# A change to a kernel

A Trainium2 kernel in raw Bass. Each change is traced through the code before it is run; then its result is given, and at the end why.

## The inputs

From the reference program:

~~~python
kernel_name = 'mk_macaron_d2_jaxref_r8_98b5f8'
~~~

The reference program's inputs, by name, type and shape:

~~~text
L0_attn_hidden_states: float32 [4, 512, 256]
L0_attn_Wq: float32 [3072, 256]
L0_attn_Wkva: float32 [128, 256]
L0_attn_kv_a_norm_weight: float32 [64]
L0_attn_Wkvb: float32 [4096, 64]
L0_attn_Wo: float32 [256, 2048]
L0_attn_cos: float32 [1, 64]
L0_attn_sin: float32 [1, 64]
L0_ffn_weight: float32 [256, 256]
L0_ffn_rram_variation: float32 [256, 256]
L1_attn_W_K: float32 [16, 128, 256]
L1_attn_W_Q: float32 [16, 128, 256]
L1_attn_W_V: float32 [16, 128, 256]
L1_attn_W_O: float32 [256, 2048]
L1_ffn_gate_weight: float32 [128, 256]
L1_ffn_gate_up_proj: float32 [48, 192, 256]
L1_ffn_down_proj: float32 [48, 256, 96]
L1_ffn_old_to_new: int32 [128]
~~~

## The kernel

This version passes the check below. Parts that the changes do not touch are left out, as marked.

~~~python
from contextlib import ExitStack
import numpy as np
import concourse.bass as bass
from concourse import mybir
F32 = mybir.dt.float32
F16 = mybir.dt.float16
BF16 = mybir.dt.bfloat16
I32 = mybir.dt.int32
U32 = mybir.dt.uint32
ALU = mybir.AluOpType
ACT = mybir.ActivationFunctionType
X = mybir.AxisListType.X
P = 128
T, D = 2048, 256
NT = T // P
S, B = 512, 4
TPB = S // P
KD = D // P
H = 16
NOPE, ROPE, LORA, DV = 128, 64, 64, 128
E_OLD, E, INTER, CAP, TOPK = 128, 48, 96, 96, 8
SLOTS = E * CAP
W_SCALE = 1024.0
P_SCALE = 4096.0
O_SCALE = 16.0
FREE = 1
Q_AT = {3: 0, 2: 512, 0: 896, 1: 1024}
K_AT = {0: 0, 1: 512, 3: 896, 2: 1024}
CAUSAL = 1280
def dyn(start, size):
    return bass.ds(start, size)
class Chain:
    def __init__(self, eng, done, start, per):
        self.eng, self.done, self.start, self.per, self.n = eng, done, start, per, 0
    def link(self, ins, spare=None):
        self.n += 1
        ins.then_inc(self.done, 1)
        self.eng.wait_ge(self.done, self.start + self.n)
        if spare is not None:
            self.eng.memset(spare, 0.0)
    def end(self):
        assert self.n == self.per, self.n
def prepare(nc, d, G, sem, sb, ps):
# ... lines 44 to 48 left out
    ZR = 12
    with ExitStack() as c, nc.Block("prepare") as block:
# ... lines 51 to 62 left out
        def _(sp):
            sp.dma_start(w[:, :, :], d["ffn_wT"].rearrange("(k p) o -> p k o", p=P)).then_inc(loaded_w, 16)
            sp.dma_start(rram[:, :, :], d["rramT"].rearrange("(k p) o -> p k o", p=P)).then_inc(loaded_w, 16)
            sp.dma_start(gate[:, :], d["gate_w"]).then_inc(loaded_g, 16)
            sp.dma_start(o2n_i[:, :], d["o2n"]).then_inc(loaded_g, 16)
            sp.dma_start(G["x"][:, :].rearrange("p (t d) -> p t d", d=D), d["x"].rearrange("(t p) d -> p t d", p=P)).then_inc(loaded_x, 16)
            sp.wait_ge(zero_ready, 1)
            for table in ("scratch_a", "scratch_b"):
                rows = d[table].rearrange("(a p r) d -> a p (r d)", p=P, r=ZR)
                for i in range(SLOTS // (P * ZR)):
                    sp.dma_start(rows[i], zero[:, :]).then_inc(scratch, 16)
            sp.wait_ge(scratch, 16 * 2 * SLOTS // (P * ZR))
            sp.wait_ge(loaded_x, 16)
        @block.gpsimd
        def _(pool):
            for t, v in ((G["ident"], 0.0), (G["ident_h"], 0.0), (G["ident_b"], 0.0), (G["mask_b"], 0.0),
                         (G["tri_b"], 1.0), (G["ones_b"], 1.0), (ones, 1.0)):
                pool.memset(t[:, :], v).then_inc(zeroed, 1)
            pool.wait_ge(zeroed, 7)
            for t in (G["ident"], G["ident_h"], G["ident_b"]):
                pool.affine_select(out=t[:, :], in_=t[:, :], compare_op=ALU.not_equal, fill=1.0, base=0,
                                   pattern=[[-1, P]], channel_multiplier=1).then_inc(consts, 1)
            pool.affine_select(out=G["mask_b"][:, :], in_=G["mask_b"][:, :], compare_op=ALU.is_ge, fill=-1e30,
                               base=0, pattern=[[-1, P]], channel_multiplier=1).then_inc(consts, 1)
            pool.affine_select(out=G["tri_b"][:, :], in_=G["tri_b"][:, :], compare_op=ALU.is_ge, fill=0.0,
                               base=0, pattern=[[1, P]], channel_multiplier=-1).then_inc(consts, 1)
            pool.iota(cols[:, :], pattern=[[1, E]], base=0, channel_multiplier=0,
                      allow_small_or_imprecise_dtypes=True).then_inc(consts, 1)
        @block.scalar
        def _(act):
            act.wait_ge(gate_mm, 1)
            act.activation(G["gate"][:, :, 0, :], gp[:, 0:KD, :], ACT.Copy, scale=W_SCALE).then_inc(gate_hi, 1)
        @block.tensor
        def _(pe):
            pe.wait_ge(picked, 1)
            for k in range(KD):
                pe.matmul(gp[:, k, :], gate[:, k * P:(k + 1) * P], sel[:, :], start=True, stop=True)
            pe.matmul(gp[:, KD, :], ones[:, :], sel[:, :], start=True, stop=True).then_inc(gate_mm, 1)
        @block.vector
        def _(dve):
            ch = Chain(dve, chain, 0, 10)
            dve.memset(zero[:, :], 0.0).then_inc(zero_ready, 1)
            dve.wait_ge(loaded_g, 32)
            dve.wait_ge(consts, 6)
            ch.link(dve.tensor_copy(o2n[:, :], o2n_i[:, :]))
            dve.tensor_scalar(sel[:, :], cols[:, :], o2n[:, 0:1], None, ALU.is_equal).then_inc(picked, 1)
            dve.wait_ge(loaded_w, 32)
            ch.link(dve.tensor_scalar(sign[:, :, :], w[:, :, :], 0.2, None, ALU.is_gt))
            ch.link(dve.scalar_tensor_tensor(sign[:, :, :], w[:, :, :], -0.2, sign[:, :, :], ALU.is_lt, ALU.subtract))
            ch.link(dve.scalar_tensor_tensor(w[:, :, :], sign[:, :, :], -0.6, rram[:, :, :], ALU.mult, ALU.add))
            for part in range(3):
                ch.link(dve.tensor_copy(G["ffn_w"][:, :, part, :], w[:, :, :]))
                if part < 2:
                    ch.link(dve.tensor_tensor(w[:, :, :], w[:, :, :], G["ffn_w"][:, :, part, :], ALU.subtract))
            dve.wait_ge(gate_hi, 1)
            dve.scalar_tensor_tensor(G["gate"][:, :, 1, :], gp[:, 0:KD, :], W_SCALE, G["gate"][:, :, 0, :],
                                     ALU.mult, ALU.subtract)
            ch.link(dve.tensor_scalar(G["absent"][:, :], gp[:, KD, :], 0.5, -3e38, ALU.is_lt, ALU.mult))
            ch.end()
def absorb(nc, d, G, sem, sb, ps):
# ... lines 123 to 127 left out
    HPB = 4
    with ExitStack() as c, nc.Block("absorb") as block:
# ... lines 130 to 143 left out
        def _(sp):
            sp.dma_start(cs[:, 0:1], d["cos"].rearrange("a r -> r a")).then_inc(loaded["rope"], 16)
            sp.dma_start(cs[:, 1:2], d["sin"].rearrange("a r -> r a")).then_inc(loaded["rope"], 16)
            sp.dma_start(kpe[:, :], d["kpe_w"]).then_inc(loaded["rope"], 16)
            sp.dma_start(kva[:, :, :], d["kvaT"].rearrange("(k p) l -> p k l", p=P)).then_inc(loaded["kva"], 16)
            sp.dma_start(G["c_norm"][:, :], d["c_norm"]).then_inc(loaded["kva"], 16)
            kvb = d["kvb"].rearrange("(h r) l -> r h l", r=NOPE + DV)
            sp.dma_start(wq[:, :, :], d["wq"].rearrange("(h r) i -> r h i", r=NOPE + ROPE)[0:NOPE]).then_inc(loaded["wq"], 16)
            sp.dma_start(wk[:, :, :], kvb[0:NOPE]).then_inc(loaded["wk"], 16)
            sp.dma_start(wpe[:, :, :], d["wpeT"].rearrange("(k p) q -> p k q", p=P)).then_inc(loaded["wpe"], 16)
            sp.dma_start(wv[:, :, :], kvb[NOPE:NOPE + DV]).then_inc(loaded["wv"], 16)
            sp.dma_start(wo[:, :, :], d["woT"].rearrange("(h r) o -> r h o", r=DV)).then_inc(loaded["wo"], 16)
        @block.gpsimd
        def _(pool):
            pool.memset(swap[:, :], 0.0).then_inc(swap0, 1)
            pool.wait_ge(swap0, 1)
            half = ROPE // 2
            pool.affine_select(out=swap[:, :], in_=swap[:, :], compare_op=ALU.not_equal, fill=-1.0, base=half,
                               pattern=[[-1, ROPE]], channel_multiplier=1).then_inc(swap0, 1)
            pool.wait_ge(swap0, 2)
            pool.affine_select(out=swap[:, :], in_=swap[:, :], compare_op=ALU.not_equal, fill=1.0, base=-half,
                               pattern=[[-1, ROPE]], channel_multiplier=1).then_inc(swap1, 1)
        @block.tensor
        def _(pe):
            pe.wait_ge(rot_made, 1)
            pe.matmul(rp[0:ROPE, 0, :], rot[:, :], rot[:, :], start=True, stop=True).then_inc(rot_mm, 1)
            pe.wait_ge(rot_sq, 1)
            for k in range(KD):
                last = pe.matmul(rp[:, 1 + k, :], kpe[:, k * P:(k + 1) * P], rr[:, :], start=True, stop=True)
            last.then_inc(pe_mm, 1)
            pe.wait_ge(loaded["wq"], 16)
            pe.wait_ge(loaded["wk"], 16)
            for g in range(H // HPB):
                for hh in range(HPB):
                    h = g * HPB + hh
                    for k in range(KD):
                        at = (k * HPB + hh) * LORA
                        last = pe.matmul(bank[g][:, at:at + LORA], wq[:, h, k * P:(k + 1) * P], wk[:, h, :],
                                         start=True, stop=True)
                last.then_inc(filled, 1)
            pe.wait_ge(loaded["wv"], 16)
            pe.wait_ge(loaded["wo"], 16)
            for g in range(H // 4):
                pe.wait_ge(done, g + 1)
                for hh in range(4):
                    h = g * 4 + hh
                    last = pe.matmul(bank[g][(hh % 2) * 64:(hh % 2) * 64 + 64, (hh // 2) * D:(hh // 2 + 1) * D],
                                     wv[:, h, :], wo[:, h, :], start=True, stop=True)
                last.then_inc(filled, 1)
        def nope(g, part):
            return q_w[:, :, part, g * HPB * P:(g + 1) * HPB * P].rearrange("p k (h c) -> p k h c", h=HPB)[:, :, :, 0:LORA]
        def rope(k, part):
            return q_w[:, k, part, :].rearrange("p (h c) -> p h c", h=H)[:, :, LORA:P]
        def raw_rope(k):
            return wpe[:, k, :].rearrange("p (h c) -> p h c", h=H)
        @block.scalar
        def _(act):
            act.wait_ge(loaded["wpe"], 16)
            for k in range(KD):
                act.activation(rope(k, 0), raw_rope(k), ACT.Copy, scale=W_SCALE)
            act.wait_ge(loaded["kva"], 32)
            act.activation(kv_w[:, :, 0, 0:LORA], kva[:, :, :], ACT.Copy, scale=W_SCALE)
            act.wait_ge(pe_mm, 1)
            act.activation(kv_w[:, :, 0, LORA:P], rp[:, 1:3, :], ACT.Copy, scale=W_SCALE).then_inc(high, 1)
            for g in range(H // HPB):
                act.wait_ge(filled, g + 1)
                for k in range(KD):
                    last = act.activation(nope(g, 0)[:, k], bank[g][:, k * 256:(k + 1) * 256].rearrange("p (h c) -> p h c", h=HPB),
                                          ACT.Copy, scale=W_SCALE)
                last.then_inc(high, 1)
            for g in range(H // 4):
                act.wait_ge(filled, 4 + g + 1)
                act.activation(vo_w[:, 2 * g:2 * g + 2, 0, :], bank[g][:, :].rearrange("p (a o) -> p a o", a=2),
                               ACT.Copy, scale=W_SCALE).then_inc(high, 1)
        @block.vector
        def _(dve):
            ch = Chain(dve, chain, 0, 2)
            dve.wait_ge(loaded["rope"], 48)
            dve.wait_ge(swap1, 1)
            ch.link(dve.tensor_scalar(rot[:, :], swap[:, :], cs[:, 1:2], None, ALU.mult))
            dve.scalar_tensor_tensor(rot[:, :], G["ident"][0:ROPE, 0:ROPE], cs[:, 0:1], rot[:, :],
                                     ALU.mult, ALU.add).then_inc(rot_made, 1)
            dve.wait_ge(rot_mm, 1)
            dve.tensor_copy(rr[:, :], rp[0:ROPE, 0, :]).then_inc(rot_sq, 1)
            dve.wait_ge(high, 1)
            for k in range(KD):
                dve.scalar_tensor_tensor(rope(k, 1), raw_rope(k), W_SCALE, rope(k, 0), ALU.mult, ALU.subtract)
            dve.scalar_tensor_tensor(kv_w[:, :, 1, 0:LORA], kva[:, :, :], W_SCALE, kv_w[:, :, 0, 0:LORA],
                                     ALU.mult, ALU.subtract)
            dve.scalar_tensor_tensor(kv_w[:, :, 1, LORA:P], rp[:, 1:3, :], W_SCALE, kv_w[:, :, 0, LORA:P],
                                     ALU.mult, ALU.subtract)
            for g in range(H // HPB):
                dve.wait_ge(high, g + 2)
                for k in range(KD):
                    last = dve.scalar_tensor_tensor(nope(g, 1)[:, k], bank[g][:, k * 256:(k + 1) * 256].rearrange("p (h c) -> p h c", h=HPB),
                                                    W_SCALE, nope(g, 0)[:, k], ALU.mult, ALU.subtract)
                last.then_inc(done, 1)
            for g in range(H // 4):
                dve.wait_ge(high, 4 + g + 2)
                last = dve.scalar_tensor_tensor(vo_w[:, 2 * g:2 * g + 2, 1, :], bank[g][:, :].rearrange("p (a o) -> p a o", a=2),
                                                W_SCALE, vo_w[:, 2 * g:2 * g + 2, 0, :], ALU.mult, ALU.subtract)
            ch.link(last)
            ch.end()
def tiles(nc, d, G, sem, sb, ps, tag, ffn=False, latent=False, route=False):
    def s(name, used=True):
        return sem(f"{tag}_{name}") if used else None
    W = TPB * D
# ... lines 251 to 263 left out
    LN_CHAIN, FFN_CHAIN = 2, 2
    with ExitStack() as c, nc.Block(f"tiles_{tag}") as block:
# ... lines 266 to 284 left out
        if route:
# ... lines 286 to 301 left out
            CHAIN = 20
        def h_of(g):
            return h[:, dyn(g * W, W)] if route else h[:, :]
        @block.gpsimd
        def _(pool):
            pool.memset(minus_half[:, :], -0.5).then_inc(consts, 1)
            if route:
                pool.iota(first_slot[:, :, :], pattern=[[0, TPB], [CAP, E]], base=0, channel_multiplier=0,
                          allow_small_or_imprecise_dtypes=True).then_inc(consts, 1)
            pool.wait_ge(consts, 1 + int(route))
            with pool.Fori(0, norms * B) as n:
                pool.wait_ge(stat_ready, n + 1)
                pool.tensor_tensor(rstd[:, :], var[:, :], minus_half[:, :], ALU.pow).then_inc(rstd_ready, 1)
            if route:
                for t in range(NT):
                    if t % TPB == 0:
                        pool.wait_ge(idx_ready, FREE + t // TPB + 1)
                    for k in range(TOPK):
                        at = t * TOPK + k
                        pool.indirect_dma_start(
                            out=d["scratch_a"], out_offset=bass.IndirectOffsetOnAxis(ap=G["slot"][:, at:at + 1], axis=0),
                            in_=h[:, t * D:(t + 1) * D], in_offset=None, bounds_check=SLOTS - 1,
                            oob_is_err=False).then_inc(scattered, 16)
                pool.wait_ge(scattered, 16 * NT * TOPK)
        @block.scalar
        def _(act):
            act.sem_inc(h_turned, FREE)
            if ffn:
                with act.Fori(0, B) as g:
                    act.wait_ge(q_turned, g + 1)
                    act.activation(qT[:, :, :], q_ps[:, :, :], ACT.Copy).then_inc(qT_ready, 1)
            with act.Fori(0, B) as g:
                act.wait_ge(h_ready, g + 1)
                act.wait_ge(h_turned, FREE + g)
                act.activation(h_parts[:, 0, :], h_of(g), ACT.Copy).then_inc(h_hi, 1)
                act.wait_ge(h_turned, FREE + g + 1)
                act.activation(hT[:, 0, :, dyn(g * S, S)], turn_ps[:, 0, :, :], ACT.Copy).then_inc(hT_a, 1)
            if latent:
                with act.Fori(0, B) as g:
                    act.wait_ge(c_ready, FREE + g + 1)
                    act.activation(G["c"][:, dyn(g * TPB, TPB), 0, :], ckv[:, :, :], ACT.Copy).then_inc(c_hi, 1)
                    act.wait_ge(k_turned, g + 1)
                    act.activation(G["kT"][:, :, dyn(g * S, S)], k_ps[:, :, :], ACT.Copy).then_inc(kT_ready, 1)
            if route:
                with act.Fori(0, B) as g:
                    act.wait_ge(top_ready, g + 1)
                    for j in range(TPB):
                        last = act.activation(prob[:, j, :], logit[:, j, :], ACT.Exp, bias=ntop[:, j:j + 1])
                    last.then_inc(e_ready, 1)
# ... lines 351 to 421 left out
        def _(dve):
            def layernorm(g, turn, done):
                ch = Chain(dve, chain, turn * LN_CHAIN, LN_CHAIN)
                for j in range(TPB):
# ... lines 426 to 429 left out
                ch.link(last)
                dve.tensor_scalar(var[:, :], mv[:, :, 1], 1e-5, None, ALU.add).then_inc(stat_ready, 1)
                dve.wait_ge(rstd_ready, turn + 1)
                for j in range(TPB):
                    at = j * D
# ... lines 435 to 439 left out
            if ffn:
                ffn_chain = s("ffn_chain")
                with dve.Fori(0, B) as g:
                    layernorm(g, g, ffn_chain)
                    dve.wait_ge(ffn_chain, g * FFN_CHAIN + 1)
                    dve.tensor_scalar(above[:, :], h_of(g), 0.33, None, ALU.is_gt).then_inc(ffn_chain, 1)
                    dve.wait_ge(ffn_chain, g * FFN_CHAIN + 2)
                    dve.scalar_tensor_tensor(q[:, dyn(g * W, W)], h_of(g), -0.33, above[:, :],
                                             ALU.is_lt, ALU.subtract).then_inc(q_ready, 1)
                with dve.Fori(0, B) as g:
                    dve.wait_ge(y_ready, g + 1)
                    dve.scalar_tensor_tensor(x[:, dyn(g * W, W)], y_ps[:, :], -0.25, x[:, dyn(g * W, W)],
                                             ALU.mult, ALU.add).then_inc(x_added, 1)
                dve.wait_ge(x_added, FREE + B)
            with dve.Fori(0, B) as g:
                layernorm(g, g + B * int(ffn), h_ready)
                dve.wait_ge(h_hi, g + 1)
                dve.wait_ge(h_ready, g + 1)
                dve.tensor_tensor(h_parts[:, 1, :], h_of(g), h_parts[:, 0, :], ALU.subtract).then_inc(h_lo, 1)
                dve.wait_ge(h_turned, FREE + g + 1)
                dve.tensor_copy(hT[:, 1, :, dyn(g * S, S)], turn_ps[:, 1, :, :]).then_inc(hT_v, 1)
            if latent:
                latent_chain = s("latent_chain")
                dve.sem_inc(c_lo, FREE)
                with dve.Fori(0, B) as g:
# ... lines 465 to 470 left out
                    ch.end()
                    dve.tensor_scalar(var[:, :], var[:, :], 1 / LORA, 1e-6, ALU.mult, ALU.add).then_inc(stat_ready, 1)
                    dve.wait_ge(rstd_ready, g + 1 + B * (1 + int(ffn)))
                    for j in range(TPB):
# ... lines 475 to 478 left out
                    dve.tensor_tensor(G["c"][:, dyn(g * TPB, TPB), 1, :], ckv[:, :, :],
                                      G["c"][:, dyn(g * TPB, TPB), 0, :], ALU.subtract).then_inc(c_lo, 1)
            if route:
                zeroed = s("sum_zeroed")
# ... lines 483 to 485 left out
                with dve.Fori(0, B) as g:
# ... lines 487 to 494 left out
                    ch.link(last)
                    dve.tensor_scalar(ntop[:, :], top[:, :, 0], -1.0, None, ALU.mult).then_inc(top_ready, 1)
                    ch.link(dve.tensor_scalar(edge[:, :], top[:, :, TOPK - 1], -1e38, None, ALU.max))
                    for j in range(TPB):
# ... lines 499 to 529 left out
                    dve.scalar_tensor_tensor(G["slot"][:, dyn(g * TPB * TOPK, TPB * TOPK)], flat, -1.0, late[:, :],
                                             ALU.add, ALU.add).then_inc(idx_ready, 1)
                    ch.end()
def experts(nc, d, G, sem, sb, ps, tag):
    def s(name):
        return sem(f"{tag}_{name}")
    EC = 4
    NCH = E // EC
    SW = 256
# ... lines 539 to 542 left out
    CHAIN = 3
    with ExitStack() as c, nc.Block(f"experts_{tag}") as block:
# ... lines 545 to 551 left out
        t_ps = ps("t_ps", [P, EC, SW], F32, c)
# ... lines 553 to 559 left out
        def _(sp):
            def load(n, par):
                for m in range(EC):
                    sp.dma_start(gu[par][:, m], gu_d[n, :, m]).then_inc(loaded[par], 16)
                sp.dma_start(dn[par][:, :, :], dn_d[n]).then_inc(loaded[par], 16)
                sp.dma_start(xs[par][:, :, :], xs_d[n]).then_inc(loaded[par], 16)
            load(0, 0)
            load(1, 1)
            for n in range(NCH):
                sp.wait_ge(y_ready, FREE + n + 1)
                sp.dma_start(ys_d[n], ys[n % 2][:, :, :]).then_inc(stored[n % 2], 16)
                if n + 2 < NCH:
                    load(n + 2, n % 2)
            for par in range(2):
                sp.wait_ge(stored[par], 16 + 16 * NCH // 2)
        LOADS = 16 * (EC + 2)
        @block.tensor
        def _(pe):
            def turn(it, n, par):
                pe.wait_ge(loaded[par], LOADS * (it + 1))
                pe.wait_ge(xT_ready, FREE + n)
                for m in range(EC):
                    for k in range(KD):
                        last = pe.transpose(t_ps[:, m, k * CAP:(k + 1) * CAP], xs[par][:, m, k * P:(k + 1) * P],
                                            G["ident"][0:CAP, 0:CAP])
                last.then_inc(turned, 1)
            def up(n, par):
                pe.wait_ge(xT_ready, FREE + n + 1)
                pe.wait_ge(h_ready, FREE + n)
                for m in range(EC):
                    for half in range(2):
                        for k in range(KD):
                            last = pe.matmul(gu_ps[0:INTER, m, half * CAP:(half + 1) * CAP],
                                             gu[par][:, m, k, half * INTER:(half + 1) * INTER],
                                             xT[:, m, k * CAP:(k + 1) * CAP], start=k == 0, stop=k == KD - 1)
                last.then_inc(gu_mm, 1)
            def down(n, par):
                pe.wait_ge(h_ready, FREE + n + 1)
                pe.wait_ge(y_ready, FREE + n)
                for m in range(EC):
                    last = pe.matmul(y_ps[0:CAP, m, :], hid[:, m, :], dn[par][:, m, :], start=True, stop=True)
                last.then_inc(y_mm, 1)
            for free in (xT_ready, h_ready, y_ready):
                pe.sem_inc(free, FREE)
            turn(0, 0, 0)
            with pe.Fori(0, NCH // 2 - 1) as it:
                for par in range(2):
                    n = it * 2 + par
                    up(n, par)
                    turn(it + par, n + 1, 1 - par)
                    down(n, par)
            it = NCH // 2 - 1
            up(2 * it, 0)
            turn(it, 2 * it + 1, 1)
            down(2 * it, 0)
            up(2 * it + 1, 1)
            down(2 * it + 1, 1)
        @block.scalar
        def _(act):
            with act.Fori(0, NCH) as n:
                act.wait_ge(turned, n + 1)
                act.activation(xT[:, :, :], t_ps[:, :, 0:KD * CAP], ACT.Copy).then_inc(xT_ready, 1)
                act.wait_ge(gu_mm, n + 1)
                act.activation(e[:, :, :], gu_ps[0:INTER, :, 0:CAP], ACT.Exp, scale=-1.0).then_inc(e_ready, 1)
        @block.vector
        def _(dve):
            for par in range(2):
                dve.sem_inc(stored[par], 16)
            with dve.Fori(0, NCH // 2) as it:
                for par in range(2):
                    n = it * 2 + par
                    ch = Chain(dve, chain, n * CHAIN, CHAIN)
                    dve.wait_ge(e_ready, n + 1)
                    ch.link(dve.tensor_scalar(e[:, :, :], e[:, :, :], 1.0, None, ALU.add))
                    ch.link(dve.reciprocal(e[:, :, :], e[:, :, :]))
                    ch.link(dve.tensor_tensor(e[:, :, :], gu_ps[0:INTER, :, 0:CAP], e[:, :, :], ALU.mult))
                    dve.tensor_tensor(hid[:, :, :], gu_ps[0:INTER, :, CAP:2 * CAP], e[:, :, :], ALU.mult).then_inc(h_ready, 1)
                    ch.end()
                    dve.wait_ge(y_mm, n + 1)
                    dve.wait_ge(stored[par], 16 * (it + 1))
                    dve.tensor_copy(ys[par][:, :, :], y_ps[0:CAP, :, :]).then_inc(y_ready, 1)
    NB = 4
    gathered = [s(f"gathered{i}") for i in range(NB)]
    cleared, combined, cchain = s("cleared"), s("combined"), s("combine_chain")
    with ExitStack() as c, nc.Block(f"combine_{tag}") as block:
        y = [sb(f"y{i}", [P, TOPK, D], F32, c) for i in range(NB)]
        @block.gpsimd
        def _(pool):
            pool.wait_ge(cleared, NB)
            for t in range(NT):
                if t >= NB:
                    pool.wait_ge(combined, t - NB + 1)
                for k in range(TOPK):
                    at = t * TOPK + k
                    pool.indirect_dma_start(
                        out=y[t % NB][:, k, :], out_offset=None, in_=d["scratch_b"],
                        in_offset=bass.IndirectOffsetOnAxis(ap=G["slot"][:, at:at + 1], axis=0),
                        bounds_check=SLOTS - 1, oob_is_err=False).then_inc(gathered[t % NB], 16)
        @block.vector
        def _(dve):
            for i in range(NB):
                dve.memset(y[i][:, :, :], 0.0).then_inc(cleared, 1)
            with dve.Fori(0, NT // NB) as it:
                for i in range(NB):
                    dve.wait_ge(gathered[i], 16 * TOPK * (it + 1))
                    at = (it * NB + i) * D
                    for k in range(TOPK):
                        xt = G["x"][:, dyn(at, D)]
                        ins = dve.scalar_tensor_tensor(xt, y[i][:, k, :], G["slot_w"][:, dyn((it * NB + i) * TOPK + k, 1)],
                                                       xt, ALU.mult, ALU.add)
                        if k < TOPK - 1:
                            ins.then_inc(cchain, 1)
                            dve.wait_ge(cchain, (it * NB + i) * (TOPK - 1) + k + 1)
                    ins.then_inc(combined, 1)
def load_l1(nc, d, G, sem, sb, ps, c):
# ... lines 675 to 679 left out
    with ExitStack() as c1, nc.Block("load_l1") as block:
# ... lines 681 to 687 left out
        def _(sp):
            for i in range(4):
                if i >= 2:
                    sp.wait_ge(low, i - 1)
                sp.dma_start(view[i], src[i]).then_inc(raw_in[i], 16)
        @block.scalar
        def _(act):
            for i in range(4):
                act.wait_ge(raw_in[i], 16)
                act.activation(parts[i][:, :, 0, :], view[i], ACT.Copy, scale=W_SCALE).then_inc(high, 1)
        @block.vector
        def _(dve):
            for i in range(4):
                dve.wait_ge(high, i + 1)
                dve.scalar_tensor_tensor(parts[i][:, :, 1, :], view[i], W_SCALE, parts[i][:, :, 0, :],
                                         ALU.mult, ALU.subtract).then_inc(low, 1)
def attention(nc, d, G, sem, sb, ps, tag, latent):
    def s(name):
        return sem(f"{tag}_{name}")
    NPROJ = 1 if latent else 3
    NO = H // 2 if latent else H
    scale = (NOPE + ROPE if latent else DV) ** -0.5
    proj_mm, proj_hi, proj_done = s("proj_mm"), s("proj_hi"), s("proj_done")
    s_mm, max_ready, exp_done, rinv_ready, p_ready = s("scores_mm"), s("max_ready"), s("exp_done"), s("rinv_ready"), s("p_ready")
    turned, t_hi, t_done = s("p_turned"), s("pT_hi"), s("pT_done")
    o_mm, o_hi, o_done, y_mm, y_done = s("o_mm"), s("o_hi"), s("o_done"), s("y_mm"), s("y_done")
    v_ready = s("v_ready") if latent else None
    hT = G["hT"]
    order = (3, 2, 0, 1)
    PIECES = 4
    HALVES = 2
    QUERY, KEYS, VALUES = range(3)
    def proj_count(b, h, which):
        if latent:
            return b * H + h
        if which == VALUES:
            return b * 3 * H + (2 * H + h if isinstance(h, int) and h >= H - 2 else h * 3 + 5)
        if which == KEYS:
            return b * 3 * H + (1 + h if isinstance(h, int) and h < 2 else h * 3 - 2)
        return b * 3 * H + h * 3
    with ExitStack() as c, nc.Block(f"attention_{tag}") as block:
        qT = [sb(f"qT{i}", [P, 2, S], F16, c) for i in range(2)]
        if latent:
            v = [sb("v_batch", [P, TPB, 2, LORA], F16, c)] * 2
        else:
            kTh = [sb(f"kTh{i}", [P, 2, S], F16, c) for i in range(2)]
            v = [sb(f"v{i}", [P, TPB, 2, P], F16, c) for i in range(2)]
        p = [sb(f"p{i}", [P, CAUSAL], F32, c) for i in range(2)]
        pT = [sb(f"pT{i}", [P, 2, CAUSAL], F16, c) for i in range(2)]
        nmax = [sb(f"nmax{i}", [P, TPB], F32, c) for i in range(2)]
        scaled = sb("scaled", [P, 2], F32, c)
        total = [sb(f"total{i}", [P, TPB], F32, c) for i in range(2)]
        rinv = [sb(f"rinv{i}", [P, TPB], F32, c) for i in range(2)]
        oT = sb("oT", [P, NO, 2, S], F16, c)
        s_ps = ps("s_ps", [P, 1536], F32, c)
        t_ps = ps("pt_ps", [P, 1536], F32, c)
        o_ps = ps("o_ps", [P, S], F32, c)
        a_ps = ps("a_ps", [P, S], F32, c)
        def heads(eng, step, finish, start):
            with eng.Fori(0, B) as b:
                start(b)
                step(b, 0, 0)
                step(b, 1, 1)
                with eng.Fori(2, H - 4, 2) as h:
                    step(b, h, 0)
                    step(b, h + 1, 1)
                for h in range(H - 4, H):
                    step(b, h, h % 2)
                finish(b)
        def inner(h):
            return not isinstance(h, int)
        def first(b, h, par, project):
            if not inner(h) and h == 0:
                project(b, 0, 0, QUERY)
                if latent:
                    project(b, 1, 1, QUERY)
                else:
                    project(b, 0, 0, KEYS)
                    project(b, 1, 1, KEYS)
        @block.tensor
        def _(pe):
            def project(b, h, par, which):
                pe.wait_ge(proj_done, FREE + proj_count(b, h, which))
                tok = dyn(b * S, S)
                if which != VALUES:
                    w = G["q_w"] if latent else (G["w_q"], G["w_k"])[which]
                    for k in range(KD):
                        for a, x in ((0, 0), (0, 1), (1, 0)):
                            last = pe.matmul(a_ps[:, :], w[:, k, a, dyn(h * P, P)], hT[:, k, x, tok],
                                             start=k + a + x == 0, stop=k * a == 1)
                else:
                    for j in range(TPB):
                        for k in range(KD):
                            for a, x in ((0, 0), (0, 1), (1, 0)):
                                last = pe.matmul(a_ps[:, j * P:(j + 1) * P], hT[:, k, a, dyn(b * S + j * P, P)],
                                                 G["w_v"][:, k, x, dyn(h * P, P)], start=k + a + x == 0, stop=k * a == 1)
                last.then_inc(proj_mm, 1)
            def scores(b, h, par):
# ... lines 786 to 788 left out
                if not inner(h) and h == 0:
                    pe.wait_ge(y_done, FREE + b)
                for i, upto in zip(order, (1, 3, 3, 4)):
                    pe.wait_ge(exp_done, n * PIECES + upto)
                    cols = (i + 1) * P
                    here = s_ps[:, Q_AT[i]:Q_AT[i] + cols]
                    for e, (a, x) in enumerate(((0, 0), (0, 1), (1, 0))):
                        keys = G["kT"][:, x, dyn(b * S, cols)] if latent else kTh[par][:, x, 0:cols]
                        last = pe.matmul(here, qT[par][:, a, i * P:(i + 1) * P], keys, start=e == 0, stop=e == 2)
# ... lines 798 to 800 left out
                    last.then_inc(s_mm, 1)
            def turn(b, h, par):
                n = b * H + h
                pe.wait_ge(p_ready, n * PIECES + PIECES)
                for half, tiles in enumerate(((0,), (1, 3, 2))):
                    pe.wait_ge(t_done, n * HALVES + half + 1)
                    for j in tiles:
                        for i in range(j, TPB):
                            at = K_AT[j] + (i - j) * P
                            last = pe.transpose(t_ps[:, at:at + P], p[par][:, Q_AT[i] + j * P:Q_AT[i] + (j + 1) * P],
                                                G["ident"][:, :])
                    last.then_inc(turned, 1)
            def outputs(b, h, pars):
                pe.wait_ge(t_done, (b * H + h) * HALVES + 2 * HALVES)
                if not latent:
                    pe.wait_ge(proj_done, FREE + proj_count(b, h, VALUES) + 1)
                pe.wait_ge(o_done, FREE + b * NO + ((h >> 1) if latent else h))
                rows = P // len(pars)
                for j in range(TPB):
                    for e, (a, x) in enumerate(((0, 0), (0, 1), (1, 0))):
                        for side, par in enumerate(pars):
                            last = pe.matmul(o_ps[side * rows:(side + 1) * rows, j * P:S], v[par][:, j, a, :],
                                             pT[par][:, x, K_AT[j]:K_AT[j] + (TPB - j) * P],
                                             start=j + e == 0, stop=j == TPB - 1 and e == 2)
                last.then_inc(o_mm, 1)
            def step(b, h, par):
                first(b, h, par, project)
                scores(b, h, par)
                if latent:
                    if inner(h) or h < H - 2:
                        project(b, h + 2, par, QUERY)
                    if par == 1 and (inner(h) or h >= 3):
                        outputs(b, h - 2, (0, 1))
                elif inner(h) or h >= 1:
                    project(b, h - 1, 1 - par, VALUES)
                if inner(h) or h >= 1:
                    turn(b, h - 1, 1 - par)
                if latent:
                    return
                if inner(h) or h < H - 1:
                    project(b, h + 1, 1 - par, QUERY)
                if inner(h) or h >= 2:
                    outputs(b, h - 2, (par,))
                if inner(h) or h < H - 2:
                    project(b, h + 2, par, KEYS)
            def finish(b):
                turn(b, H - 1, 1)
                if not latent:
                    project(b, H - 1, 1, VALUES)
                    outputs(b, H - 2, (0,))
                outputs(b, H - 1, (0, 1) if latent else (1,))
                pe.wait_ge(o_done, FREE + (b + 1) * NO)
                w = G["vo_w"] if latent else G["w_o"]
                for i in range(TPB):
                    for m in range(NO):
                        for a, x in ((0, 0), (0, 1), (1, 0)):
                            last = pe.matmul(s_ps[:, i * D:(i + 1) * D], oT[:, m, a, i * P:(i + 1) * P], w[:, m, x, :],
                                             start=m + a + x == 0, stop=m == NO - 1 and a == 1)
                last.then_inc(y_mm, 1)
            def start(b):
                if latent:
                    pe.wait_ge(v_ready, b + 1)
            for free in (proj_done, o_done, y_done):
                pe.sem_inc(free, FREE)
            pe.sem_inc(exp_done, PIECES)
            pe.sem_inc(t_done, HALVES)
            heads(pe, step, finish, start)
        def proj_out(par, which):
            if which == QUERY:
                return (lambda part: qT[par][:, part, :]), a_ps[:, :]
            if which == KEYS:
                return (lambda part: kTh[par][:, part, :]), a_ps[:, :]
            return (lambda part: v[par][:, :, part, :]), a_ps[:, :].rearrange("p (j d) -> p j d", j=TPB)
        def proj_scale(which):
            return (scale if which == QUERY else 1.0) / W_SCALE
        def o_part(at, part):
            return oT[:, at, part, :] if isinstance(at, int) else oT[:, dyn(at, 1), part, :].rearrange("p a c -> p (a c)")
        def step_of(project, scored, turn, inverse, outputs):
            def step(b, h, par):
                first(b, h, par, project)
                scored(b, h, par)
                if latent:
                    if inner(h) or h < H - 2:
                        project(b, h + 2, par, QUERY)
                    if par == 1 and (inner(h) or h >= 3):
                        outputs(b, h - 2)
                elif inner(h) or h >= 1:
                    project(b, h - 1, 1 - par, VALUES)
                inverse(b, h, par)
                if inner(h) or h >= 1:
                    turn(b, h - 1, 1 - par)
                if latent:
                    return
                if inner(h) or h < H - 1:
                    project(b, h + 1, 1 - par, QUERY)
                if inner(h) or h >= 2:
                    outputs(b, h - 2)
                if inner(h) or h < H - 2:
                    project(b, h + 2, par, KEYS)
            def finish(b):
                turn(b, H - 1, 1)
                if not latent:
                    project(b, H - 1, 1, VALUES)
                    outputs(b, H - 2)
                outputs(b, H - 1)
            return step, finish
        @block.scalar
        def _(act):
            def project(b, h, par, which):
                act.wait_ge(proj_mm, proj_count(b, h, which) + 1)
                to, src = proj_out(par, which)
                act.activation(to(0), src, ACT.Copy, scale=proj_scale(which)).then_inc(proj_hi, 1)
            def exps(b, h, par):
                for i, upto in zip(order, (1, 3, 3, 4)):
                    act.wait_ge(max_ready, (b * H + h) * PIECES + upto)
                    cols = (i + 1) * P
                    act.activation(p[par][:, Q_AT[i]:Q_AT[i] + cols], s_ps[:, Q_AT[i]:Q_AT[i] + cols], ACT.Exp,
                                   bias=nmax[par][:, i:i + 1], accum_out=total[par][:, i:i + 1]).then_inc(exp_done, 1)
            def turn(b, h, par):
                n = b * H + h
                for half, (lo, hi) in enumerate(((0, 512), (512, CAUSAL))):
                    act.wait_ge(turned, n * HALVES + half + 1)
                    act.activation(pT[par][:, 0, lo:hi], t_ps[:, lo:hi], ACT.Copy).then_inc(t_hi, 1)
            def outputs(b, h):
                at = (h >> 1) if latent else h
                act.wait_ge(o_mm, b * NO + at + 1)
                act.activation(o_part(at, 0), o_ps[:, :], ACT.Copy, scale=O_SCALE / P_SCALE).then_inc(o_hi, 1)
            def start(b):
                if latent:
                    act.wait_ge(y_mm, FREE + b)
                    act.activation(v[0][:, :, :, :], G["c"][:, dyn(b * TPB, TPB), :, 0:LORA], ACT.Copy).then_inc(v_ready, 1)
            act.sem_inc(y_mm, FREE)
            heads(act, *step_of(project, exps, turn, lambda b, h, par: None, outputs), start)
        @block.vector
        def _(dve):
            def project(b, h, par, which):
                dve.wait_ge(proj_hi, proj_count(b, h, which) + 1)
                to, src = proj_out(par, which)
                dve.scalar_tensor_tensor(to(1), src, proj_scale(which), to(0), ALU.mult, ALU.subtract).then_inc(proj_done, 1)
            def maxima(b, h, par):
                n = b * H + h
                for i, upto in zip(order, (1, 3, 3, 4)):
                    dve.wait_ge(s_mm, n * PIECES + upto)
                    dve.tensor_reduce(nmax[par][:, i:i + 1], s_ps[:, Q_AT[i]:Q_AT[i] + (i + 1) * P], X, ALU.max,
                                      negate=True).then_inc(max_ready, 1)
            def inverse(b, h, par):
                dve.wait_ge(exp_done, (b * H + h) * PIECES + 2 * PIECES)
                dve.reciprocal(rinv[par][:, :], total[par][:, :]).then_inc(rinv_ready, 1)
            def turn(b, h, par):
                n = b * H + h
                for half, (lo, hi) in enumerate(((0, 512), (512, CAUSAL))):
                    dve.wait_ge(t_hi, n * HALVES + half + 1)
                    dve.tensor_tensor(pT[par][:, 1, lo:hi], t_ps[:, lo:hi], pT[par][:, 0, lo:hi],
                                      ALU.subtract).then_inc(t_done, 1)
            def outputs(b, h):
                at = (h >> 1) if latent else h
                dve.wait_ge(o_hi, b * NO + at + 1)
                dve.scalar_tensor_tensor(o_part(at, 1), o_ps[:, :], O_SCALE / P_SCALE, o_part(at, 0), ALU.mult,
                                         ALU.subtract).then_inc(o_done, 1)
            step, last_outputs = step_of(project, maxima, turn, inverse, outputs)
            def finish(b):
                last_outputs(b)
                dve.wait_ge(y_mm, FREE + b + 1)
                dve.scalar_tensor_tensor(G["x"][:, dyn(b * TPB * D, TPB * D)], s_ps[:, 0:TPB * D], 1 / (W_SCALE * O_SCALE),
                                         G["x"][:, dyn(b * TPB * D, TPB * D)], ALU.mult, ALU.add).then_inc(y_done, 1)
            heads(dve, step, finish, lambda b: None)
        @block.gpsimd
        def _(pool):
            def step(b, h, par):
                pool.wait_ge(rinv_ready, b * H + h + 1)
                pool.tensor_tensor(scaled[:, par:par + 1], rinv[par][:, 0:1], rinv[par][:, 0:1], ALU.add)
                for i in order:
                    part = p[par][:, Q_AT[i]:Q_AT[i] + (i + 1) * P]
                    pool.tensor_scalar(part, part, rinv[par][:, i:i + 1], P_SCALE, ALU.mult, ALU.mult).then_inc(p_ready, 1)
            heads(pool, step, lambda b: None, lambda b: None)
def build(nc, d, out, until=99):
    ctx = ExitStack()
    with ctx:
        held = []
        def sem(name):
            held.append(nc.alloc_semaphore(name=name))
            return held[-1]
        def renew_semaphores():
            nc.clear_and_free_semaphores(held)
            held.clear()
            nc.all_engine_barrier()
        taken = set(d)
        def fresh(name):
            while name in taken:
                name += "_"
            taken.add(name)
            return name
        def sb(name, shape, dt=F32, c=ctx):
            return c.enter_context(nc.sbuf_tensor(fresh(name), shape, dt))
        def ps(name, shape, dt=F32, c=ctx):
            return c.enter_context(nc.psum_tensor(fresh(name), shape, dt))
        G = {"spare": sb("spare", [P, 1])}
        G["x"] = sb("x", [P, NT * D])
        G["ident"] = sb("ident", [P, P])
        G["ident_h"] = sb("ident_h", [P, P], F16)
        G["ident_b"] = sb("ident_b", [P, P], BF16)
        G["mask_b"] = sb("mask_b", [P, P], BF16)
        G["ffn_w"] = sb("ffn_w", [P, KD, 3, D], BF16)
        G["gate"] = sb("gate", [P, KD, 2, E], F16)
        G["absent"] = sb("absent", [P, E])
        G["tri_b"] = sb("tri_b", [P, P], BF16)
        G["ones_b"] = sb("ones_b", [P, P], BF16)
        G["hT"] = sb("hT", [P, KD, 2, T], F16)
        G["slot"] = sb("slot", [P, NT * TOPK], U32)
        G["slot_w"] = sb("slot_w", [P, NT * TOPK])
        prepare(nc, d, G, sem, sb, ps)
        if until > 1:
            with ExitStack() as c0:
# ... lines 1014 to 1038 left out
            def _(sp):
                sp.dma_start(out.rearrange("(t p) d -> p t d", p=P), G["x"][:, :].rearrange("p (t d) -> p t d", d=D)).then_inc(stored, 16)
                sp.wait_ge(stored, 16)
kernel_until = 99
def kernel(**inputs):
# ... lines 1044 to 1047 left out
    wq = a["L0_attn_Wq"]
    heads = wq.reshape(H, NOPE + ROPE, D)
    def turned(name):
        w = a[name]
        return w.reshape(-1, w.shape[-1]).T
    arrays = {
        "x": a["L0_attn_hidden_states"].reshape(T, D),
        "wq": wq,
        "wpeT": heads[:, NOPE:].transpose(2, 0, 1).reshape(D, H * ROPE),
        "kvaT": a["L0_attn_Wkva"][:LORA].T,
        "kpe_w": a["L0_attn_Wkva"][LORA:],
# ... lines 1059 to 1076 left out
    d = {k: nc.dram_tensor(k, v.shape, mybir.dt.from_np(v.dtype), kind="ExternalInput").ap() for k, v in arrays.items()}
    for name in ("scratch_a", "scratch_b"):
        d[name] = nc.dram_tensor(name, (SLOTS, D), F32).ap()
    out = nc.dram_tensor("out", (T, D), F32, kind="ExternalOutput").ap()
# ... lines 1081 to 1084 left out
~~~

## The check

Each version is built for the chip and then run in the instruction-level simulator with its race detector on. The run must end, and the outputs must be finite and agree with the reference within bounds. A version can fail by a data race, a semaphore race, a deadlock, NaN or inf, wrong values, a read of memory that it has not written, or a refusal by the build. The simulator fills memory that was never written with NaN and refuses most reads of bytes that still belong to an earlier tile.

## Change 1, to the kernel above

~~~diff
--- before.py
+++ after.py
@@ -735,7 +735,7 @@
         p = [sb(f"p{i}", [P, CAUSAL], F32, c) for i in range(2)]
         pT = [sb(f"pT{i}", [P, 2, CAUSAL], F16, c) for i in range(2)]
         nmax = [sb(f"nmax{i}", [P, TPB], F32, c) for i in range(2)]
-        scaled = sb("scaled", [P, 2], F32, c)
+        p_scale = sb("p_scale", [P, 1], F32, c)
         total = [sb(f"total{i}", [P, TPB], F32, c) for i in range(2)]
         rinv = [sb(f"rinv{i}", [P, TPB], F32, c) for i in range(2)]
         oT = sb("oT", [P, NO, 2, S], F16, c)
@@ -875,7 +875,7 @@
             return (scale if which == QUERY else 1.0) / W_SCALE
         def o_part(at, part):
             return oT[:, at, part, :] if isinstance(at, int) else oT[:, dyn(at, 1), part, :].rearrange("p a c -> p (a c)")
-        def step_of(project, scored, turn, inverse, outputs):
+        def step_of(project, scored, turn, outputs):
             def step(b, h, par):
                 first(b, h, par, project)
                 scored(b, h, par)
@@ -886,7 +886,6 @@
                         outputs(b, h - 2)
                 elif inner(h) or h >= 1:
                     project(b, h - 1, 1 - par, VALUES)
-                inverse(b, h, par)
                 if inner(h) or h >= 1:
                     turn(b, h - 1, 1 - par)
                 if latent:
@@ -930,7 +929,7 @@
                     act.wait_ge(y_mm, FREE + b)
                     act.activation(v[0][:, :, :, :], G["c"][:, dyn(b * TPB, TPB), :, 0:LORA], ACT.Copy).then_inc(v_ready, 1)
             act.sem_inc(y_mm, FREE)
-            heads(act, *step_of(project, exps, turn, lambda b, h, par: None, outputs), start)
+            heads(act, *step_of(project, exps, turn, outputs), start)
         @block.vector
         def _(dve):
             def project(b, h, par, which):
@@ -943,9 +942,6 @@
                     dve.wait_ge(s_mm, n * PIECES + upto)
                     dve.tensor_reduce(nmax[par][:, i:i + 1], s_ps[:, Q_AT[i]:Q_AT[i] + (i + 1) * P], X, ALU.max,
                                       negate=True).then_inc(max_ready, 1)
-            def inverse(b, h, par):
-                dve.wait_ge(exp_done, (b * H + h) * PIECES + 2 * PIECES)
-                dve.reciprocal(rinv[par][:, :], total[par][:, :]).then_inc(rinv_ready, 1)
             def turn(b, h, par):
                 n = b * H + h
                 for half, (lo, hi) in enumerate(((0, 512), (512, CAUSAL))):
@@ -957,7 +953,7 @@
                 dve.wait_ge(o_hi, b * NO + at + 1)
                 dve.scalar_tensor_tensor(o_part(at, 1), o_ps[:, :], O_SCALE / P_SCALE, o_part(at, 0), ALU.mult,
                                          ALU.subtract).then_inc(o_done, 1)
-            step, last_outputs = step_of(project, maxima, turn, inverse, outputs)
+            step, last_outputs = step_of(project, maxima, turn, outputs)
             def finish(b):
                 last_outputs(b)
                 dve.wait_ge(y_mm, FREE + b + 1)
@@ -967,11 +963,17 @@
         @block.gpsimd
         def _(pool):
             def step(b, h, par):
-                pool.wait_ge(rinv_ready, b * H + h + 1)
-                pool.tensor_tensor(scaled[:, par:par + 1], rinv[par][:, 0:1], rinv[par][:, 0:1], ALU.add)
-                for i in order:
+                n = b * H + h
+                for at, i in enumerate(order):
+                    pool.wait_ge(exp_done, n * PIECES + PIECES + at + 1)
+                    pool.tensor_tensor(rinv[par][:, i:i + 1], p_scale[:, :], total[par][:, i:i + 1],
+                                       ALU.divide).then_inc(rinv_ready, 1)
                     part = p[par][:, Q_AT[i]:Q_AT[i] + (i + 1) * P]
-                    pool.tensor_scalar(part, part, rinv[par][:, i:i + 1], P_SCALE, ALU.mult, ALU.mult).then_inc(p_ready, 1)
+                    pool.wait_ge(rinv_ready, n * PIECES + at + 2)
+                    pool.tensor_tensor(part, part, rinv[par][:, i:i + 1].to_broadcast([P, (i + 1) * P]),
+                                       ALU.mult).then_inc(p_ready, 1)
+            pool.memset(p_scale[:, :], P_SCALE).then_inc(rinv_ready, 1)
+            pool.wait_ge(rinv_ready, 1)
             heads(pool, step, lambda b: None, lambda b: None)
 def build(nc, d, out, until=99):
     ctx = ExitStack()
~~~

### Trace

1. Hunks in order.
 - Buffers: `scaled` [P, 2] F32 goes; `p_scale` [P, 1] F32 arrives in SBUF.
 - `step_of` loses its `inverse` parameter.
 - The `inverse(b, h, par)` call in `step` goes.
 - The ACT call of `step_of` drops its empty lambda.
 - DVE `inverse` goes: one wait on `exp_done`, one reciprocal from `total[par]` to `rinv[par]`, one increment of `rinv_ready`.
 - The DVE call of `step_of` changes to match.
 - Pool `step`: per piece, a wait on `exp_done`, a divide into one column of `rinv[par]`, a self-wait on `rinv_ready`, an in-place multiply of `p[par]` with `p_ready`. Before the loops, a memset of `p_scale` that increments `rinv_ready`, and a wait for 1.

2. Names. `scaled` was written only by the deleted Pool line, and its value was never used. `inverse` had one call, in `step_of`, and both callers now pass four arguments: ACT `project, exps, turn, outputs`, DVE `project, maxima, turn, outputs`. Positions match. `fresh` renames tensors if a second attention reuses a name. SBUF growth is nil.

3. Count of `rinv_ready`. The memset gives 1. For head n and position `at`, earlier divides number 4n + at, so after this divide the value is 1 + 4n + at + 1. The wait is `n * PIECES + at + 2`, the same.
 - n = 0: waits 2, 3, 4, 5.
 - n = 31: 126 to 129.
 - n = 63: 254 to 257, and 257 is the final count.
 Only Pool increments it and only Pool waits on it, so no other increment can satisfy these waits early.

4. Count of `exp_done`. PE starts it with `pe.sem_inc(exp_done, PIECES)`, 4. ACT adds one per piece in order (3, 2, 0, 1). Piece `at` of head n brings it to 4 + 4n + at + 1, exactly Pool's `n * PIECES + PIECES + at + 1`. First waits 5, 6, 7, 8; n = 31 gives 129 to 132; last 257 to 260. Could ACT's increments reach 5 before PE's 4? ACT's first exp waits on `max_ready`, that on `s_mm`, and that on a PE matmul issued after PE's `sem_inc` and its own wait for `exp_done`. The seed always comes first.

5. Does a partial count name the right piece? The Trainium skill's PSUM page says the ScalarE queue is strict FIFO, and each exp carries its own completion increment. Value 5 therefore means piece 3 of head 0, with `total[0][:, 3:4]` written by the same instruction through `accum_out`. Pool's `enumerate(order)` takes i = 3 at `at` = 0, then 2, 0, 1. Slices are 0:512, 512:896, 896:1024, 1024:1280, disjoint in `p[par]`, so ACT writing piece 2 while Pool rescales piece 3 touches other elements and another column of `total`.

6. Read after write on Pool. The memset of `p_scale` is followed by a wait for 1. The divide into `rinv[par][:, i:i + 1]` is followed by its completion wait before the multiply reads that column. The skill's GPSIMD page demands such a wait when another core's partitions are read; here the operands are the same partitions, and the wait is there regardless.

7. Reuse two heads later. ACT writes `total[par]` and `p[par]` of head n + 2, and Pool writes `rinv[par]`. PE `turn` of head n waits for `p_ready` 4n + 4, which follows all four divides and multiplies: each divide is completed by Pool's wait before its multiply, and Pool's increments reach 4n + 4 only with all four multiplies counted. That turn is issued in step n + 1, before scores of n + 2, or in `finish` at the batch end. `s_mm`, `max_ready` and ACT's exps follow from there. Pool's next write of `rinv[par]` waits on those exps, so its earlier multiply has completed too. At n = 0 and n = 2 the chain is: multiply, `p_ready` 4, PE turn, scores, maxima, exp, `exp_done` 13, divide.

8. The removed DVE wait, `n * PIECES + 2 * PIECES`, held DVE until all four exps of head n were done. Does a later DVE access need it?
 - `nmax[par]`: maxima of n + 2 waits for `s_mm` 4(n + 2) + 1. PE made that matmul after `exp_done` 4(n + 2) + 1, the first exp of n + 1, so all exps of n had finished reading `nmax[par]`. Head n + 1 uses the other buffer.
 - `s_ps` banks: maxima of n + 1 may now overlap exps of n. Piece 3 lies alone in bank 0, and PE rewrites it only after exp piece 3 of n. Pieces 2 and 0 share bank 1: PE waits for count 3, DVE for `s_mm` + 3 and ACT for `max_ready` + 3. Piece 1 in bank 2 uses 4. An early DVE read of bank 0 leaves ACT alone in banks 1 and 2.
 - `pT`, `qT`, `kTh`, `v`, `oT`: DVE writes each behind `t_hi`, `proj_hi` or `o_hi`, which follow ACT and PE steps issued after the previous readers. None rested on the exp wait.
 - `t_ps`, `a_ps`, `o_ps`: PE still waits for `t_done`, `proj_done`, `o_done`.

9. Batch end. PE `finish` writes `s_ps` columns 0 to 1023. `turn(b, H - 1, 1)` first waits for `p_ready` of the last head, hence the last exp. DVE reads `s_ps` after `y_mm`, and head 0 of the next batch waits for `y_done`. No overwrite precedes a read.

10. Deadlock. Pool's multiply needs only exps and its own divide. DVE lost a wait and gained none; PE and ACT are unchanged. No new edge returns to an exp, so no cycle arises.

11. Legality and values. All Pool operands (`p_scale`, `total`, `rinv`, `p`) are SBUF F32. The divide takes [P, 1] on each side; the multiply broadcasts a column to (i + 1) * P elements: 512, 384, 128, 256, matching each slice. `tensor_tensor` with `ALU.pow` is already used on Pool; on `ALU.divide` there the Trainium skill does not say, and nothing printed shows a refusal of it or of `to_broadcast`. The value is p * (4096 / total), against p * (1 / total) * 4096: at most a rounding apart. The row's maximum contributes exp near 1 to `total`, so the divisor is positive. `O_SCALE / P_SCALE` still undoes the same factor.

12. Weighing. Parts of `scores` are left out, but its `exp_done` wait, its `qT` matmul and its `s_mm` increment are printed. The riskiest new access is Pool reading `total[par][:, i:i + 1]` and the matching piece while ACT still works on the others; `pool.wait_ge(exp_done, n * PIECES + PIECES + at + 1)` closes it. The residual doubt is whether the builder takes the divide and the broadcast operand. A pass is forecast.

Verdict before the run: it passes the check (chance of passing: 85 in 100).

### Result

The version was refused by the build.

~~~text
AssertionError: tensor_tensor on nc.gpsimd: divide with in0 dt.float32, in1 dt.float32 and out dt.float32 has no Pool-engine datapath: with a floating-point out the Pool engine runs only pow, or add, subtract and mult on floating-point inputs (neuron-cc: NCC_IBIR766 "the Pool engine only supports pow/add/subtract/mult for float TensorTensor", or NCC_IXCG966 / NCC_IXCG083 when in0 is a 32- or 64-bit integer); use nc.vector.tensor_tensor
  line 963, in attention: @block.gpsimd
  line 977, in _: heads(pool, step, lambda b: None, lambda b: None)
  line 749, in heads: step(b, 0, 0)
  line 969, in step: pool.tensor_tensor(rinv[par][:, i:i + 1], p_scale[:, :], total[par][:, i:i + 1],
~~~

## Trying a fix

The message refuses `pool.tensor_tensor(rinv[par][:, i:i + 1], p_scale[:, :], total[par][:, i:i + 1], ALU.divide)`: all three operands are float32, and for a floating-point output the Pool engine takes only pow, add, subtract and mult. The change set this off by replacing the DVE `reciprocal` with a Pool divide; it stops at the first one, in `step(b, 0, 0)`. The other printed Pool `tensor_tensor`, with `ALU.pow` in `tiles`, is allowed, and so is the new mult. A repair that keeps the inverse on Pool can form it per piece with an allowed operation: `total` to the power -1. The constant then holds -1, and `P_SCALE` can enter at the multiply, where the earlier two-scalar `tensor_scalar` already supplied it. Using `nc.vector`, as suggested, would put the inverse back on DVE.

~~~diff
--- before.py
+++ after.py
@@ -736,5 +736,5 @@
         pT = [sb(f"pT{i}", [P, 2, CAUSAL], F16, c) for i in range(2)]
         nmax = [sb(f"nmax{i}", [P, TPB], F32, c) for i in range(2)]
-        p_scale = sb("p_scale", [P, 1], F32, c)
+        minus_one = sb("minus_one", [P, 1], F32, c)
         total = [sb(f"total{i}", [P, TPB], F32, c) for i in range(2)]
         rinv = [sb(f"rinv{i}", [P, TPB], F32, c) for i in range(2)]
@@ -967,11 +967,10 @@
                 for at, i in enumerate(order):
                     pool.wait_ge(exp_done, n * PIECES + PIECES + at + 1)
-                    pool.tensor_tensor(rinv[par][:, i:i + 1], p_scale[:, :], total[par][:, i:i + 1],
-                                       ALU.divide).then_inc(rinv_ready, 1)
+                    pool.tensor_tensor(rinv[par][:, i:i + 1], total[par][:, i:i + 1], minus_one[:, :],
+                                       ALU.pow).then_inc(rinv_ready, 1)
                     part = p[par][:, Q_AT[i]:Q_AT[i] + (i + 1) * P]
                     pool.wait_ge(rinv_ready, n * PIECES + at + 2)
-                    pool.tensor_tensor(part, part, rinv[par][:, i:i + 1].to_broadcast([P, (i + 1) * P]),
-                                       ALU.mult).then_inc(p_ready, 1)
-            pool.memset(p_scale[:, :], P_SCALE).then_inc(rinv_ready, 1)
+                    pool.tensor_scalar(part, part, rinv[par][:, i:i + 1], P_SCALE, ALU.mult, ALU.mult).then_inc(p_ready, 1)
+            pool.memset(minus_one[:, :], -1.0).then_inc(rinv_ready, 1)
             pool.wait_ge(rinv_ready, 1)
             heads(pool, step, lambda b: None, lambda b: None)
~~~

Pow on float32 is named as allowed and already serves `rstd`; the two-scalar multiply is the form of the passing kernel. `total` is positive, so its power -1 is finite, and `P_SCALE` is applied once. Each replaced instruction keeps its increment, so `rinv_ready` still runs 1, then 2 to 257, and no buffer grows. The remaining risk is a race that the refusal hid, from the removed DVE wait or the earlier Pool reads; the printed waits appear to order both. Chance of passing: 90 in 100.

The patched version passed the check.

The run confirms the legality of the pow and the order of its per-piece waits; the patched version was not run on a chip. The patch cures the fault: the inverse stays on Pool and DVE keeps no wait for it. It gives up the folded factor of 4096 and the broadcast multiply. The run does not show whether `to_broadcast` would have been accepted, nor was any hunk tested alone.

## Why change 1 failed

The rule comes from the build's message, and it concerns the operation, the engine and the dtypes; counts and order of events play no part. Before the change these lines were safe because the inverse was a DVE `reciprocal`. Pool then did only an add in `tensor_tensor` and the two multiplications of its `tensor_scalar`, so no Pool instruction in the head loop divided.

On a chip. The build refuses this version, so no program exists and nothing reaches a chip.

The trace in hindsight. Step 11 went wrong. It noted that "`tensor_tensor` with `ALU.pow` is already used on Pool", and of `ALU.divide` that "nothing printed shows a refusal of it". Silence was taken as permission, although the step was meant to show each new operand and operation legal for its engine.

The printed code gave a hint, though not the rule. `pool.tensor_tensor(rstd[:, :], var[:, :], minus_half[:, :], ALU.pow)` forms a reciprocal square root by pow, and the deleted `inverse` ran `dve.reciprocal` on the Vector engine. No Pool instruction printed in the kernel before the change divides. Step 12 did name the divide as part of the residual doubt, yet forecast a pass.

The counts in steps 3 and 4 recount correctly, and the patched version keeps them. The broadcast multiply that step 11 also doubted is absent from the patched version.

To carry over. When a change moves arithmetic to the Pool engine, check each new `tensor_tensor` operation against the set that engine runs: with a floating-point output, the message allows pow, or add, subtract and mult on floating-point inputs. A reciprocal there can be written as pow with exponent -1, as the patched version does.
